# A change to a kernel

A Trainium2 kernel in raw Bass. Each change is traced through the code before it is run; then its result is given, and at the end why.

## The inputs

From the reference program:

~~~python
kernel_name = 'mk_perceiver_d1_seqx_r8_52d259'
~~~

The reference program's inputs, by name, type and shape:

~~~text
x: float32 [16, 32, 128]
ctx_1024: float32 [16, 512, 128]
mask_BxS2_bf1: bool [16, 512]
L0_xattn_ln1_s: float32 [128]
L0_xattn_ln1_b: float32 [128]
L0_xattn_lnc_s: float32 [128]
L0_xattn_lnc_b: float32 [128]
L0_xattn_Wq: float32 [128, 1024]
L0_xattn_Wkv: float32 [128, 2048]
L0_xattn_null_kv: float32 [2, 64]
L0_xattn_Wo: float32 [1024, 128]
L0_xattn_lno_s: float32 [128]
L0_xattn_lno_b: float32 [128]
L0_attn_w_qkv: float32 [128, 384]
L0_attn_b_qkv: float32 [384]
L0_attn_w_out: float32 [128, 128]
L0_attn_b_out: float32 [128]
L0_ffn_gate_w: float32 [128, 8]
L0_ffn_dense_1_w: float32 [8, 512, 128]
L0_ffn_dense_1_b: float32 [8, 512]
L0_ffn_dense_2_w: float32 [8, 128, 256]
L0_ffn_dense_2_b: float32 [8, 128]
~~~

## The kernel

This version passes the check below. Parts that the changes do not touch are left out, as marked.

~~~python
from contextlib import ExitStack
import concourse.bass as bass
from concourse import mybir
ALU = mybir.AluOpType
ACT = mybir.ActivationFunctionType
AX = mybir.AxisListType
F32 = mybir.dt.float32
I32 = mybir.dt.int32
BF16 = mybir.dt.bfloat16
U8 = mybir.dt.uint8
P = 128
B, N, C = 16, 32, 128
M = 512
H, D = 16, 64
GB = P // N
G = B // GB
T = M // P
HG = H // GB
KC = H * D // P
LD = C // 16
LR = 32 // LD
LJ = N + 1
PADS = 64 - N
E = 8
EB = 4
PASS = ((range(0, G - 1), slice(0, (G - 1) * P)), (range(G - 1, G), slice((G - 1) * P, G * P)))
BODY_STEPS = 54
POOL_STEPS = 33
SCALE = H ** -0.5
BIG = 3e38
MAGIC = 0x5F3759DF
V_LN1S, V_LN1B, V_LNCS, V_LNCB, V_BQ, V_BK, V_BV, V_NK, V_NV = range(9)
V_B1 = 9
V_N = V_B1 + E * 4
K_ID, K_R, K_V, K_IOTA = 0, P, P + LR, 2 * P + LR
K_COLS = K_IOTA + E
def at(t, i):
    return t[i] if isinstance(i, int) else t[bass.ds(i, 1)].squeeze(0)
def col(t, i):
    return t[:, i] if isinstance(i, int) else t[:, bass.ds(i, 1)].squeeze(1)
class Chain:
    def __init__(self, eng, sem):
        self.eng, self.sem, self.n, self.base = eng, sem, 0, 0
    def link(self, ins):
        ins.then_inc(self.sem, 1)
        self.n += 1
        self.eng.wait_ge(self.sem, self.base + self.n)
    def loop(self, it, per_body):
        self.start = self.n
        self.base = it * per_body
        self.per_body = per_body
    def end(self, times):
        assert self.n - self.start == self.per_body, (self.n - self.start, self.per_body)
        self.n += (times - 1) * self.per_body
        self.base = 0
def inv_sqrt(eng, link, tmp, out, var, eps, n, stt):
    v, a = (t[:, 0:n] for t in tmp)
    link(eng.tensor_scalar(v, var, eps, None, ALU.add))
    link(eng.tensor_scalar(out.bitcast(I32), v.bitcast(I32), -0.5, float(MAGIC), ALU.mult, ALU.add))
    for _ in range(3):
        link(eng.tensor_tensor(a, out, out, ALU.mult))
        if stt:
            link(eng.scalar_tensor_tensor(a, a, -0.5, v, ALU.mult, ALU.mult))
            link(eng.scalar_tensor_tensor(out, a, 1.5, out, ALU.add, ALU.mult))
        else:
            link(eng.tensor_tensor(a, a, v, ALU.mult))
            link(eng.tensor_scalar(a, a, -0.5, 1.5, ALU.mult, ALU.add))
            link(eng.tensor_tensor(out, out, a, ALU.mult))
def perceiver(nc, x, ctx_in, mask, vec, rows, const, wqT, wkT, wvT, wv, wo, wqkv, wout, gate, w1, w2, b2, out):
    with ExitStack() as ctx:
        def sb(name, shape, dt=F32):
            return ctx.enter_context(nc.sbuf_tensor(name, shape, dt))
        def ps(name, shape=(P, 512)):
            return ctx.enter_context(nc.psum_tensor(name, list(shape), F32))
        def sem(name):
            return ctx.enter_context(nc.semaphore(name))
        X = sb("X", [P, G, C])
        VEC = sb("VEC", [P, V_N])
        ROWS = sb("ROWS", [P, 3, C])
        CON = sb("CON", [P, K_COLS])
# ... lines 81 to 89 left out
        CTX = sb("CTX", [P, B, T, C])
        MK8 = sb("MK8", [P, B, M], U8)
        MB = sb("MB", [P, 2, M], BF16)
        A = sb("A", [P, H, C])
        Bm = sb("Bm", [P, H, C])
        U = sb("U", [P, P])
        NVW = sb("NVW", [P, C])
# ... lines 97 to 101 left out
        SNR = sb("SNR", [P, B, N])
        rowtmp = sb("rowtmp", [P, G, C])
        NC = sb("NC", [P, GB, T, C])
        cnT = sb("cnT", [P, 2, M])
        QK = sb("QK", [P, GB, H, N])
        SM = sb("SM", [P, GB, HG, M])
        PT = sb("PT", [P, T, M])
        AC = sb("AC", [P, H, P])
        PNR = sb("PNR", [P, GB, N])
        PNT = sb("PNT", [P, P])
# ... lines 112 to 137 left out
        XR = sb("XR", [P, GB, LR, N])
# ... lines 139 to 143 left out
        SL = sb("SL", [P, 16, LJ])
        PL = sb("PL", [P, 16, N])
        PLT = sb("PLT", [P, 4, P])
# ... lines 147 to 163 left out
        gp2 = sb("gp2", [P, G])
        gwT = sb("gwT", [E, G * P])
        b1g = sb("b1g", [P, E, 2])
        b1v = sb("b1v", [P, E, 2])
        W1s = [sb(f"W1s{i}", [P, 2, 2, P]) for i in range(EB)]
        W2s = [sb(f"W2s{i}", [P, 2, C]) for i in range(EB)]
        for b in range(0, 2 * (E - EB), 2):
            W1s.append(CTX[:, b, :, :].rearrange("p (v i) m -> p v i m", v=2))
            W2s.append(CTX[:, b + 1, 0:2, :])
        hg, hv = [SM[:, 2 * i, 0:2, :] for i in range(2)], [SM[:, 2 * i, 2:4, :] for i in range(2)]
        hs, hT = [SM[:, 2 * i + 1, 0:2, :] for i in range(2)], [SM[:, 2 * i + 1, 2:4, :] for i in range(2)]
        pS = [ps("pS0"), ps("pS1")]
        pP = [ps("pP0"), ps("pP1")]
        pA, pC = ps("pA"), ps("pC")
        pM = [ps("pM0"), ps("pM1")]
        ld_x, ld_vec, ld_con, ld_rows = sem("ld_x"), sem("ld_vec"), sem("ld_con"), sem("ld_rows")
        ld_wq, ld_wk, ld_wvT, ld_wv, ld_wo = sem("ld_wq"), sem("ld_wk"), sem("ld_wvT"), sem("ld_wv"), sem("ld_wo")
        ld_ctx = [sem(f"ld_ctx{g}") for g in range(G)]
        ld_mask = sem("ld_mask")
        ld_loc, ld_wl = sem("ld_loc"), sem("ld_wl")
# ... lines 184 to 201 left out
        qk_ready, qk_copied = sem("qk_ready"), sem("qk_copied")
        scores_ready, shift_ready, exp_done = sem("scores_ready"), sem("shift_ready"), sem("exp_done")
        probs_normed = sem("probs_normed")
        probsT_ready, pt_copied = sem("probsT_ready"), sem("pt_copied")
        pv_ready, ac_copied, pnT_ready = sem("pv_ready"), sem("ac_copied"), sem("pnT_ready")
        out_ready, out_copied = sem("out_ready"), sem("out_copied")
        l_xn, l_xT, l_xTc = sem("l_xn"), sem("l_xT"), sem("l_xTc")
        l_q, l_k, l_v = sem("l_q"), sem("l_k"), sem("l_v")
        l_kc, l_vc = sem("l_kc"), sem("l_vc")
        pad_ready = sem("pad_ready")
        l_s, l_sub, l_exp, l_p, l_pT, l_pTc = (sem("l_s"), sem("l_sub"), sem("l_exp"), sem("l_p"), sem("l_pT"),
                                               sem("l_pTc"))
        l_s1 = sem("l_s1")
        l_o, l_oc, l_y, l_yc = sem("l_o"), sem("l_oc"), sem("l_y"), sem("l_yc")
        f_n, f_T, f_Tc, f_g, f_gc, f_gd, f_ge, f_w, f_wT, f_wTc, f_b, done = (
            sem(f"f_{n}") for n in ("n", "T", "Tc", "g", "gc", "gd", "ge", "w", "wT", "wTc", "b", "done"))
        e_h, e_hc, e_sg, e_hT, e_y, e_yc = (sem(f"e_{n}") for n in ("h", "hc", "sg", "hT", "y", "yc"))
        x1_ready, x2_ready, st_out = sem("x1_ready"), sem("x2_ready"), sem("st_out")
        def passed(eng, i):
            if not isinstance(i, int):
                eng.sem_inc(wait_passed[eng.engine], 1)
        ident = CON[:, K_ID:K_ID + P]
        block = ctx.enter_context(nc.Block())
        @block.sync
        def _(sp):
            sp.dma_start(X[:, :, :], x.rearrange("(g p) c -> p g c", p=P)).then_inc(ld_x, 16)
            sp.dma_start(VEC[:, :], vec).then_inc(ld_vec, 16)
            sp.dma_start(CON[:, :], const).then_inc(ld_con, 16)
            sp.dma_start(WqT[:, :, :], wqT.rearrange("(k p) c -> p k c", p=P)).then_inc(ld_wq, 16)
            sp.dma_start(WkT[:, :, :], wkT.rearrange("(k p) c -> p k c", p=P)).then_inc(ld_wk, 16)
            for g in range(G):
                sp.dma_start(CTX[:, GB * g:GB * (g + 1), :, :],
                             ctx_in[GB * g * M:GB * (g + 1) * M, :].rearrange("(b p t) c -> p b t c", p=P, t=T)
                             ).then_inc(ld_ctx[g], 16)
                if g == 0:
                    sp.dma_start(Wv[:, :], wv).then_inc(ld_wv, 16)
                    sp.dma_start(WvT[:, :, :], wvT.rearrange("(k p) c -> p k c", p=P)).then_inc(ld_wvT, 16)
                    sp.dma_start(Wo[:, :, :], wo.rearrange("(k p) c -> p k c", p=P)).then_inc(ld_wo, 16)
            sp.dma_start(ROWS[:, :, :], rows.broadcast_to([P, 3, C])).then_inc(ld_rows, 16)
            sp.dma_start(Wqkv[:, :], wqkv).then_inc(ld_loc, 16)
            sp.dma_start(Wout[:, :], wout).then_inc(ld_loc, 16)
            sp.dma_start(Gate[:, :], gate).then_inc(ld_loc, 16)
            sp.dma_start(B2[:, :], b2).then_inc(ld_loc, 16)
            for e in range(E):
                if e == EB:
                    sp.wait_ge(ctx_normed, 2 * GB)
                sp.dma_start(W1s[e][:, :, :, :], w1[e]).then_inc(ld_e[e], 16)
                sp.dma_start(W2s[e][:, :, :], w2[e]).then_inc(ld_e[e], 16)
            sp.wait_ge(done, 1)
            sp.dma_start(out.rearrange("(g p) c -> p g c", p=P), X[:, :, :]).then_inc(st_out, 16)
            sp.wait_ge(st_out, 16)
        @block.gpsimd
        def _(pool):
# ... lines 255 to 257 left out
            def mask_bias(b, k):
                pool.tensor_copy(MB[:, k, :], col(MK8, b)).then_inc(mask_copied, 1)
                pool.wait_ge(mask_copied, b + 1)
                passed(pool, b)
                pool.tensor_scalar(MB[:, k, :], MB[:, k, :], BIG, -BIG, ALU.mult, ALU.add).then_inc(mask_ready, 1)
            ch = Chain(pool, pool_step)
            def link(ins):
                ch.link(ins)
                passed(pool, ch.base)
            def ctx_inv(k, pairs):
                c = slice(k * T, (k + 2) * T)
                pool.wait_ge(moments_ready, pairs)
                passed(pool, pairs)
                inv_sqrt(pool, link, (cn_v, cn_a), crs[:, c], cmv[:, c, 1], 1e-6, 2 * T, False)
                link(pool.tensor_tensor(cnm[:, c], cmv[:, c, 0], crs[:, c], ALU.mult))
                pool.tensor_scalar(cnm[:, c], cnm[:, c], -1.0, None, ALU.mult).then_inc(inv_ready, 1)
            def out_norm(g):
                xr = col(X, g)
# ... lines 276 to 279 left out
                link(pool.tensor_tensor(y1[:, :], y1[:, :], ROWS[:, 1, :], ALU.add))
                pool.tensor_tensor(xr, xr, y1[:, :], ALU.add).then_inc(x1_ready, 1)
            pool.wait_ge(ld_mask, 16)
            mask_bias(0, 0)
            mask_bias(1, 1)
            def masks(b):
                for k in range(2):
                    pool.wait_ge(masked, (b + k - 1) * HG)
                    mask_bias(b + k, k)
            def body(it, first=False):
                masks(it * GB + 2)
                ctx_inv(0, it * 2 + 1)
                if not first:
                    out_norm(it - 1)
                masks(it * GB + 4)
                ctx_inv(2, it * 2 + 2)
# ... lines 296 to 305 left out
        def _(act):
            act.dma_start(MK8[:, :, :].rearrange("p b m -> p (b m)"), mask.broadcast_to([P, B * M])).then_inc(ld_mask, 16)
            def copy_cT(b, k, first=False):
# ... lines 309 to 311 left out
                act.activation(cnT[:, k % 2, :], pC[:, :], ACT.Identity, bias=VEC[:, V_LNCB:V_LNCB + 1],
                               scale=VEC[:, V_LNCS:V_LNCS + 1]).then_inc(cT_copied, 1)
            def copy_qk(g, first=False):
                for q in range(HG):
# ... lines 316 to 327 left out
            def copy_pT(b, tiles, first=False):
                for t in tiles:
                    act.wait_ge(probsT_ready, b * T + t + 1)
                    if t == 0 and not first:
                        act.wait_ge(pv_ready, b)
                    act.copy(PT[:, t, :], pP[t % 2][:, :]).then_inc(pt_copied, 1)
            def ctx_apply(g, k):
                if k % 2 == 0:
# ... lines 336 to 340 left out
                ins.then_inc(ctx_normed, 1)
            def copy_ac(b, k, reads=None):
                act.wait_ge(pv_ready, b + 1)
                if reads is not None:
                    act.wait_ge(out_ready, reads)
                act.activation(AC[:, :, N * k:N * k + N], pA[:, :].rearrange("p (h i) -> p h i", h=H), ACT.Identity,
                               bias=VEC[:, V_LNCB:V_LNCB + 1], scale=VEC[:, V_LNCS:V_LNCS + 1]).then_inc(ac_copied, 1)
            def copy_out(g):
                act.wait_ge(out_ready, g + 1)
                act.copy(OUT1[:, :], pC[:, 0:C]).then_inc(out_copied, 1)
            def copy_xgT(g):
                act.wait_ge(l_xT, g + 1)
                act.copy(xgT[:, :], pC[:, 0:P])
                act.copy(XR[:, :, :, :], pC[:, 0:P].rearrange("p (b i) -> p b i", b=GB).unsqueeze(2)
                         .broadcast_to([P, GB, LR, N])).then_inc(l_xTc, 1)
            def local_qk(g):
                act.wait_ge(l_k, g + 1)
                act.activation(qT[:, :], pM[0][:, 0:P], ACT.Identity, bias=qbias[:, :], scale=LD ** -0.5)
                for r in range(LR):
                    ins = act.activation(Kbd[:, :, r, 0:N], pM[0][:, P:2 * P].rearrange("p (b i) -> p b i", b=GB),
                                         ACT.Identity, bias=kbias[:, r:r + 1], scale=CON[:, K_R + r:K_R + r + 1])
                ins.then_inc(l_kc, 1)
            def local_exp(g):
                act.wait_ge(l_sub, g + 1)
                act.activation(SL[:, :, :], SL[:, :, :], ACT.Exp).then_inc(l_exp, 1)
            def copy_plT(g):
                act.wait_ge(l_pT, g + 1)
                act.copy(PLT[:, :, :].rearrange("p a b -> p (a b)"), pM[0][:, :]).then_inc(l_pTc, 1)
# ... lines 369 to 375 left out
            for q in range(H // 4):
                act.wait_ge(wA_ready, q + 1)
                copy_heads(A, (pP, pS), q, wA_copied)
            act.wait_ge(xT_ready, 1)
            act.activation(xnT[:, :], pM[1][:, :], ACT.Identity, bias=VEC[:, V_LN1B:V_LN1B + 1],
                           scale=VEC[:, V_LN1S:V_LN1S + 1]).then_inc(xT_copied, 1)
            act.wait_ge(sn_ready, 1)
            act.copy(sn_pad[:, :], pM[0][:, :]).then_inc(sn_copied, 1)
            copy_qk(0, True)
            copy_cT(0, 0, True)
            for q in range(H // 4):
                act.wait_ge(wB_ready, q + 1)
                copy_heads(Bm, (pP, pM), q, wB_copied)
            exps(0, 0)
            copy_cT(1, 1, True)
# ... lines 391 to 393 left out
            def body(it, first=False, last=False):
                for k in range(GB):
                    b = it * GB + k
                    ahead = HG if k < 2 else HG - 1
                    if not (first and k == 0):
                        copy_ac(b - 1, (k - 1) % GB, it if k == 1 and not first else None)
                    if k == 2 and not first:
                        copy_xgT(it - 1)
                    if not (last and k == GB - 1):
                        exps(b + 1, (k + 1) % GB, range(ahead))
                    if not (first and k == 0 or last and k > 0):
                        ctx_apply(it + (k + 3) // GB, (k + 3) % GB)
                    if k == 0 and not first:
                        copy_out(it - 1)
                    if k == 1 and not last:
                        copy_qk(it + 1)
                    copy_pT(b, (0, 1), first and k == 0)
                    if not (last and k == GB - 1):
                        exps(b + 1, (k + 1) % GB, range(ahead, HG))
                    if k == 2 and not first:
                        local_qk(it - 1)
                    if not (last and k > 0):
                        copy_cT(b + 3, k + 1)
                    copy_pT(b, (2,))
                    if k == 3 and not first:
                        copy_plT(it - 1)
                    copy_pT(b, (3,))
                    if k == 2 and not first:
                        local_exp(it - 1)
            act.wait_ge(pad_ready, 1)
            body(0, first=True)
            with act.Fori(1, G - 1) as it:
                body(it)
            body(G - 1, last=True)
            copy_ac(B - 1, GB - 1)
            copy_out(G - 1)
            def copy_fnT(p):
                act.wait_ge(f_T, p + 1)
                act.copy(fnT[:, PASS[p][1]], (pA, pC)[p][:, 0:len(PASS[p][0]) * P]).then_inc(f_Tc, 1)
            def gelu(n):
                toks = PASS[0][1]
                for i in range(2):
                    act.wait_ge(e_hc, n * 2 + i + 1)
                    act.activation(hs[n % 2][:, i, toks], hg[n % 2][:, i, toks], ACT.Gelu_apprx_sigmoid).then_inc(e_sg, 1)
            def gelu2(n, odd):
                toks = PASS[1][1]
                act.wait_ge(e_hc, n * 2 + 2)
                act.activation(hs[odd][:, :, toks], hg[odd][:, :, toks], ACT.Gelu_apprx_sigmoid).then_inc(e_sg, 2)
            def gate_exp(p):
                act.wait_ge(f_gd, p + 1)
                gs = slice(PASS[p][0][0], PASS[p][0][-1] + 1)
                act.activation(gp2[:, gs], gd[:, gs], ACT.Exp).then_inc(f_ge, 1)
            copy_fnT(0)
            gelu(0)
            copy_xgT(G - 1)
            gate_exp(0)
            gelu(1)
            local_qk(G - 1)
            gelu(2)
            gelu(3)
            local_exp(G - 1)
            gelu(4)
            gelu(5)
            copy_plT(G - 1)
            gelu(6)
            gelu(7)
            copy_fnT(1)
            gate_exp(1)
            gelu2(E, 0)
            gelu2(E + 1, 1)
            act.wait_ge(f_wT, 1)
            act.copy(gwT[:, :], pM[0][0:E, :]).then_inc(f_wTc, 1)
            with act.Fori(1, E // 2) as it:
                for odd in range(2):
                    gelu2(it * 2 + E + odd, odd)
        @block.tensor
        def _(pe):
            def head_products(L, R, banks, q, done):
                for a in range(2):
                    for e in range(2):
                        ins = pe.matmul(banks[q % 2][e][:, a * C:(a + 1) * C], L[64 * e:64 * e + 64, 2 * q + a, :],
                                        R[64 * e:64 * e + 64, 2 * q + a, :], start=True, stop=True)
                ins.then_inc(done, 1)
            pe.wait_ge(ld_wq, 16)
# ... lines 478 to 482 left out
            for q in range(H // 4):
                if q >= 2:
                    pe.wait_ge(wA_copied, q - 1)
                head_products(WqT, WkT, (pP, pS), q, wA_ready)
            pe.wait_ge(x_normed, 1)
            pe.wait_ge(ld_con, 16)
# ... lines 489 to 509 left out
            def scores(b, k, g, quartets=range(HG), first=False):
# ... lines 511 to 514 left out
                for q in quartets:
                    if not (first and q < 2):
                        pe.wait_ge(masked, b * HG + q - 1)
                    pe.matmul(pS[q % 2][:, :], QK[:, k, 4 * q:4 * q + 4, :].rearrange("p h i -> p (h i)"),
                              cnT[:, k % 2, :], start=True, stop=True).then_inc(scores_ready, 1)
            def probs_T(b, k, t, first=False):
# ... lines 521 to 594 left out
            def local_pT(g):
                pe.wait_ge(l_p, g + 1)
                for r in range(4):
                    ins = pe.transpose(pM[0][:, r * P:(r + 1) * P],
                                       PL[:, 4 * r:4 * r + 4, :].rearrange("p h j -> p (h j)"), ident)
                ins.then_inc(l_pT, 1)
            def local_pv(g):
                pe.wait_ge(l_pTc, g + 1)
                passed(pe, g)
                for b in range(GB):
                    for r in range(4):
                        ins = pe.matmul(pM[1][32 * r:32 * r + 32, N * b:N * b + N], Vbd[:, b, 32 * r:32 * r + 32],
                                        PLT[:, r, N * b:N * b + N], start=True, stop=True)
                ins.then_inc(l_o, 1)
            def local_out(g):
                pe.wait_ge(l_oc, g + 1)
                pe.matmul(pM[1][:, P:2 * P], oT[:, :], Wout[:, :], start=True, stop=True).then_inc(l_y, 1)
            def body(it, first=False, last=False):
                for k in range(GB):
                    b = it * GB + k
                    if not (last and k >= GB - 2):
                        scores(b + 2, (k + 2) % GB, it + (k + 2) // GB, range(0, 2))
                    probs_T(b, k, 0, first and k == 0)
                    if not (last and k >= GB - 2):
                        scores(b + 2, (k + 2) % GB, it + (k + 2) // GB, range(2, HG))
                    if k == 0 and not first:
                        project(it - 1, b + 3)
                    if k == 1 and not last:
                        qk(it + 1)
                    if k == 2 and not first:
                        local_qkv(it - 1)
                    probs_T(b, k, 1, first and k == 0)
                    if not (last and k > 0):
                        if k == 0 and not first:
                            pe.wait_ge(out_copied, it)
                        if k == 2 and not first:
                            pe.wait_ge(l_xTc, it)
                        ctx_T(b + 3, (k + 3) % GB)
                    probs_T(b, k, 2)
                    pv(b, k, 0, first and k == 0)
                    if k == 3 and not first:
                        local_pT(it - 1)
                    probs_T(b, k, 3)
                    pv(b, k, 1)
                    if k == 2 and not first:
                        local_scores(it - 1)
                    if k == 3 and not first:
                        local_pv(it - 1)
                    pv(b, k, 2)
                    if k == 3 and not first:
                        local_out(it - 1)
                    pv(b, k, 3)
                    if k == 1 and not first:
                        local_T(it - 1, B if last else b + 4)
# ... lines 649 to 654 left out
            def gate(p):
                groups, toks = PASS[p]
                bank = (pA, pC)[p]
                pe.wait_ge(f_n, p + 1)
                for i, g in enumerate(groups):
                    ins = pe.transpose(bank[:, i * P:(i + 1) * P], fn[:, g, :], ident)
                ins.then_inc(f_T, 1)
                pe.wait_ge(f_Tc, p + 1)
                for i, g in enumerate(groups):
                    ins = pe.matmul(bank[:, 384 + i * E:384 + (i + 1) * E], fnT[:, g * P:(g + 1) * P], Gate[:, :],
                                    start=True, stop=True)
                ins.then_inc(f_g, 1)
            def hidden(n):
                pe.wait_ge(ld_e[n], 32)
                for i in range(2):
                    if n:
                        pe.wait_ge(e_hc, n * 2 + i - 1)
                    for v in range(2):
                        ins = pe.matmul((pS, pP)[i][v][:, PASS[0][1]], W1s[n][:, v, i, :], fnT[:, PASS[0][1]],
                                        start=True, stop=True)
                    ins.then_inc(e_h, 1)
            def hidden2(n):
                pe.wait_ge(e_hc, max(n - 1, E) * 2)
                for i in range(2):
                    for v in range(2):
                        ins = pe.matmul((pS, pP)[n % 2][v][:, i * P:(i + 1) * P], W1s[n - E][:, v, i, :],
                                        fnT[:, PASS[1][1]], start=True, stop=True)
                ins.then_inc(e_h, 2)
            def down(p, n):
                pe.wait_ge(e_hT, n * 2 + 2)
                if n:
                    pe.wait_ge(e_yc, n - p * (n > E))
                if n == 0 or n == E + 1:
                    pe.wait_ge(f_gc, p + 1)
                bank = pC if p and n % 2 else pA
                for g in PASS[p][0]:
                    for i in range(2):
                        ins = pe.matmul(bank[:, g * C:(g + 1) * C], hT[n % 2][:, i, g * P:(g + 1) * P],
                                        W2s[n % E][:, i, :], start=(i == 0), stop=(i == 1))
                ins.then_inc(e_y, 1)
            pe.wait_ge(ac_copied, B)
            gate(0)
# ... lines 697 to 704 left out
            hidden(3)
            down(0, 2)
            local_scores(G - 1)
            hidden(4)
            down(0, 3)
            hidden(5)
            down(0, 4)
            local_pT(G - 1)
            hidden(6)
            down(0, 5)
            local_pv(G - 1)
            hidden(7)
            local_out(G - 1)
            down(0, 6)
            gate(1)
            hidden2(E)
            down(0, E - 1)
            for e in range(1, E):
                hidden2(E + e)
                if e == 3:
                    pe.wait_ge(f_w, 2)
                    for g in range(G):
                        ins = pe.transpose(pM[0][0:E, g * P:(g + 1) * P], gw[:, g, :], ident)
                    ins.then_inc(f_wT, 1)
                if e == 5:
                    pe.wait_ge(f_wTc, 1)
                    for g in range(G):
                        ins = pe.matmul(pM[1][:, g * C:(g + 1) * C], gwT[:, g * P:(g + 1) * P], B2[:, :],
                                        start=True, stop=True)
                    ins.then_inc(f_b, 1)
                down(1, E + e - 1)
            down(1, 2 * E - 1)
        @block.vector
        def _(dve):
# ... lines 739 to 760 left out
            dve.wait_ge(blk_zero, 3)
            place(NKblk, lambda e, kp: VEC[64 * e:64 * e + 64, V_NK:V_NK + 1].broadcast_to([64, 4]), nk_placed)
            dve.wait_ge(ld_x, 16)
            link(norm_rows(lambda g: rowtmp[:, g, :], lambda g: X[:, g, :], 1e-5, G))
            norm_rows(lambda g: rowtmp[:, g, :], lambda g: rowtmp[:, g, :], 1e-6, G).then_inc(x_normed, 1)
            def ctx_stats(g, k):
                passed(dve, g)
                for t in range(T):
                    src = CTX[:, GB * g + k, t, :] if isinstance(g, int) else col(CTX, g * GB + k)[:, t, :]
                    ins = dve.bn_stats(cstat[:, k * T + t, :], src)
                return ins
# ... lines 772 to 795 left out
            def mask_max(b, k):
# ... lines 797 to 807 left out
                dve.scalar_tensor_tensor(snm[:, k, :], null, SCALE, negm[:, k, :], ALU.mult,
                                         ALU.add).then_inc(shift_ready, 1)
            def sums(b, k):
                dve.wait_ge(exp_done, (b + 1) * (HG + 1))
# ... lines 812 to 817 left out
            def local_norm1(g):
                dve.wait_ge(out_copied, g + 1)
                passed(dve, g)
                link(dve.bn_stats(ostat[:, :], OUT1[:, :]))
                passed(dve, g)
                link(dve.bn_aggr(omv[:, :], ostat[:, :]))
                inv_sqrt(dve, link, (nt_v, nt_a), ors[:, :], omv[:, 1:2], 1e-6, 1, True)
                dve.sem_inc(out_inv, 1)
            def local_norm2(g):
                xr = col(X, g)
                dve.wait_ge(x1_ready, g + 1)
                norm_rows(lambda _: xg[:, :], lambda _: xr, 1e-5, 1).then_inc(l_xn, 1)
            def local_v(g):
                dve.wait_ge(l_v, g + 1)
                dve.tensor_tensor(Vbd[:, :, :], pM[1][:, :].rearrange("p (b c) -> p b c", b=GB),
                                  CON[:, K_V:K_V + C].unsqueeze(1).broadcast_to([P, GB, C]), ALU.mult).then_inc(l_vc, 1)
            def local_max(g):
                dve.wait_ge(l_s1, g * 2 + 2)
                views = [pM[i][:, 0:2 * LR * LJ].rearrange("p (h j) -> p h j", j=LJ) for i in range(2)]
                for i in range(2):
                    ins = dve.tensor_reduce(lmax[:, 8 * i:8 * i + 8], views[i], AX.X, ALU.max)
                link(ins)
                for i in range(2):
                    ins = dve.tensor_tensor(SL[:, 8 * i:8 * i + 8, :], views[i],
                                            lmax[:, 8 * i:8 * i + 8].unsqueeze(2).broadcast_to([P, 8, LJ]),
                                            ALU.subtract)
                ins.then_inc(l_sub, 1)
            def local_probs(g):
                dve.wait_ge(l_exp, g + 1)
                link(dve.tensor_scalar(SL[:, :, N:LJ], SL[:, :, N:LJ], float(PADS), None, ALU.mult))
                link(dve.tensor_reduce(lden[:, :], SL[:, :, :], AX.X, ALU.add))
                link(dve.reciprocal(lrec[:, :], lden[:, :]))
                dve.tensor_tensor(PL[:, :, :], SL[:, :, 0:N], lrec[:, :].unsqueeze(2).broadcast_to([P, 16, N]),
                                  ALU.mult).then_inc(l_p, 1)
            def local_o(g):
                dve.wait_ge(l_o, g + 1)
                dve.tensor_scalar(oT[:, :], pM[1][:, 0:P], VEC[:, V_BV:V_BV + 1], None, ALU.add).then_inc(l_oc, 1)
            def local_add(g):
                xr = col(X, g)
                dve.wait_ge(l_y, g + 1)
                link(dve.tensor_tensor(xr, xr, pM[1][:, P:2 * P], ALU.add))
                link(dve.tensor_tensor(xr, xr, ROWS[:, 2, :], ALU.add))
            mask_max(0, 0)
            first_norm(2)
            mask_max(1, 1)
            sums(0, 0)
            for g in range(1, G):
                dve.wait_ge(ld_ctx[g], 16)
            dve.wait_ge(ld_rows, 16)
            dve.tensor_scalar(qbias[:, :], VEC[:, V_BQ:V_BQ + 1], LD ** -0.5, None, ALU.mult)
            link(dve.tensor_scalar(kbias[:, :], CON[:, K_R:K_R + LR], VEC[:, V_BK:V_BK + 1], None, ALU.mult))
            for b in range(GB):
                ins = dve.tensor_copy(Kbd[:, b, :, N], kbias[:, :])
            ins.then_inc(pad_ready, 1)
            def body(it, first=False, last=False):
                for k in range(GB):
                    b = it * GB + k
                    if not (last and k >= GB - 2):
                        mask_max(b + 2, (k + 2) % GB)
                    if k == 2 and not first:
                        local_v(it - 1)
                    if k == 3 and not first:
                        local_probs(it - 1)
                    if k == GB - 1:
                        if not first:
                            dve.wait_ge(out_ready, it)
                        dve.transpose(PNT[:, :], PNR[:, :, :].rearrange("p k g -> p (k g)")).then_inc(pnT_ready, 1)
                        dve.wait_ge(pnT_ready, it + 1)
                    if not last and k == 0:
                        ctx_moments(it + 1, 0).then_inc(moments_ready, 1)
                    if not (last and k == GB - 1):
                        sums(b + 1, (k + 1) % GB)
                    if k == 1 and not first:
                        local_norm2(it - 1)
                    if not last and k == 1:
                        ctx_moments(it + 1, 2).then_inc(moments_ready, 1)
                    if k == 0 and not first:
                        local_norm1(it - 1)
                    if k == 2 and not first:
                        local_max(it - 1)
                    if k == 3 and not first:
                        local_o(it - 1)
                        local_add(it - 1)
# ... lines 901 to 906 left out
            def ffn_norm(groups):
                norm_rows(lambda i: fn[:, groups[i], :], lambda i: X[:, groups[i], :], 1e-5,
                          len(groups)).then_inc(f_n, 1)
            def gate_best(p):
                gs = slice(PASS[p][0][0], PASS[p][0][-1] + 1)
                n = gs.stop - gs.start
                dve.wait_ge(f_g, p + 1)
                ins = dve.tensor_copy(gt[:, gs, :].rearrange("p g e -> p (g e)"), (pA, pC)[p][:, 384:384 + n * E])
                ins.then_inc(f_gc, 1)
                dve.wait_ge(f_gc, p + 1)
                def first_best(src, m, one_hot):
                    link(dve.tensor_reduce(m[:, gs], src[:, gs, :], AX.X, ALU.max))
                    link(dve.tensor_tensor(g_a[:, gs, :], src[:, gs, :], over_experts(m, gs), ALU.is_equal))
                    link(dve.tensor_tensor(g_a[:, gs, :], g_a[:, gs, :],
                                           CON[:, K_IOTA:K_IOTA + E].unsqueeze(1).broadcast_to([P, n, E]), ALU.mult))
                    link(dve.tensor_reduce(gi[:, gs], g_a[:, gs, :], AX.X, ALU.max))
                    link(dve.tensor_tensor(one_hot[:, gs, :], g_a[:, gs, :], over_experts(gi, gs), ALU.is_equal))
                first_best(gt, gm1, g_is1)
                link(dve.scalar_tensor_tensor(g_rest[:, gs, :], g_is1[:, gs, :], -BIG, gt[:, gs, :], ALU.mult, ALU.add))
                first_best(g_rest, gm2, g_is2)
                dve.tensor_tensor(gd[:, gs], gm2[:, gs], gm1[:, gs], ALU.subtract).then_inc(f_gd, 1)
            def over_experts(t, gs):
                return t[:, gs].unsqueeze(2).broadcast_to([P, gs.stop - gs.start, E])
            def gate_weights(p):
                gs = slice(PASS[p][0][0], PASS[p][0][-1] + 1)
                dve.wait_ge(f_ge, p + 1)
                link(dve.tensor_scalar(gp1[:, gs], gp2[:, gs], 1.0, None, ALU.add))
                link(dve.reciprocal(gp1[:, gs], gp1[:, gs]))
                link(dve.tensor_tensor(gp2[:, gs], gp2[:, gs], gp1[:, gs], ALU.mult))
                link(dve.tensor_tensor(g_is1[:, gs, :], g_is1[:, gs, :], over_experts(gp1, gs), ALU.mult))
                link(dve.tensor_tensor(g_is2[:, gs, :], g_is2[:, gs, :], over_experts(gp2, gs), ALU.mult))
                dve.tensor_tensor(gw[:, gs, :], g_is1[:, gs, :], g_is2[:, gs, :], ALU.add).then_inc(f_w, 1)
                dve.wait_ge(f_w, p + 1)
            def clip(n):
                toks = PASS[0][1]
                for i in range(2):
                    dve.wait_ge(e_h, n * 2 + i + 1)
                    if i == 0 and n >= 2:
                        dve.wait_ge(e_hT, n * 2 - 2)
                    dve.tensor_scalar(hg[n % 2][:, i, toks], (pS, pP)[i][0][:, toks], b1g[:, n, i:i + 1], 9.0, ALU.add,
                                      ALU.min)
                    dve.tensor_scalar(hv[n % 2][:, i, toks], (pS, pP)[i][1][:, toks], b1v[:, n, i:i + 1], -8.0,
                                      ALU.add, ALU.max).then_inc(e_hc, 1)
            def clip2(n, e, odd):
                toks = PASS[1][1]
                dve.wait_ge(e_h, n * 2 + 2)
                dve.wait_ge(e_hT, n * 2 - 2)
                for i in range(2):
                    bank = slice(i * P, (i + 1) * P)
                    dve.tensor_scalar(hg[odd][:, i, toks], (pS, pP)[odd][0][:, bank], col(b1g, e)[:, i:i + 1], 9.0,
                                      ALU.add, ALU.min)
                    dve.tensor_scalar(hv[odd][:, i, toks], (pS, pP)[odd][1][:, bank], col(b1v, e)[:, i:i + 1], -8.0,
                                      ALU.add, ALU.max).then_inc(e_hc, 1)
            def swiglu(n):
                toks = PASS[0][1]
                dve.wait_ge(e_hc, n * 2 + 2)
                for i in range(2):
                    dve.wait_ge(e_sg, n * 2 + i + 1)
                    if i == 0 and n >= 2:
                        dve.wait_ge(e_y, n - 1)
                    dve.scalar_tensor_tensor(hT[n % 2][:, i, toks], hv[n % 2][:, i, toks], 10.0, hs[n % 2][:, i, toks],
                                             ALU.min, ALU.mult).then_inc(e_hT, 1)
            def swiglu2(n, odd):
                toks = PASS[1][1]
                dve.wait_ge(e_sg, n * 2 + 2)
                dve.wait_ge(e_y, n - 1)
                dve.scalar_tensor_tensor(hT[odd][:, :, toks], hv[odd][:, :, toks], 10.0, hs[odd][:, :, toks],
                                         ALU.min, ALU.mult).then_inc(e_hT, 2)
            def add_expert(p, n, e, bank=pA):
                dve.wait_ge(e_y, n + 1)
                if not (isinstance(n, int) and n == 0):
                    dve.wait_ge(e_yc, n)
                for g in PASS[p][0]:
                    ins = dve.scalar_tensor_tensor(X[:, g, :], bank[:, g * C:(g + 1) * C],
                                                   col(gw.rearrange("p g e -> p e g"), e)[:, g:g + 1], X[:, g, :],
                                                   ALU.mult, ALU.add)
                ins.then_inc(e_yc, 1)
            def expert_step(e):
                clip(e)
                add_expert(0, e - 1, e - 1)
                swiglu(e)
            ffn_norm(PASS[0][0])
            b1 = VEC[:, V_B1:V_B1 + 4 * E].rearrange("p (e v i) -> p e v i", v=2, i=2)
            dve.tensor_copy(b1g[:, :, :], b1[:, :, 0, :])
            link(dve.tensor_scalar(b1v[:, :, :], b1[:, :, 1, :], 1.0, None, ALU.add))
            local_norm1(G - 1)
            clip(0)
            local_norm2(G - 1)
            swiglu(0)
            gate_best(0)
            clip(1)
            gate_weights(0)
            add_expert(0, 0, 0)
            swiglu(1)
            local_v(G - 1)
            expert_step(2)
            expert_step(3)
            local_max(G - 1)
            expert_step(4)
            local_probs(G - 1)
            expert_step(5)
            expert_step(6)
            local_o(G - 1)
            clip(E - 1)
            local_add(G - 1)
            ffn_norm(PASS[1][0])
            add_expert(0, E - 2, E - 2)
            swiglu(E - 1)
            gate_best(1)
            clip2(E, 0, 0)
            add_expert(0, E - 1, E - 1)
            gate_weights(1)
            clip2(E + 1, 1, 1)
            swiglu2(E, 0)
            with dve.Fori(0, E // 2 - 1) as it:
                for j in range(2):
                    e = it * 2 + 1 + j
                    clip2(e + E + 1, e + 1, j)
                    swiglu2(e + E, 1 - j)
                    add_expert(1, e + E - 1, e - 1, (pA, pC)[j])
            swiglu2(2 * E - 1, 1)
            add_expert(1, 2 * E - 2, E - 2, pA)
            add_expert(1, 2 * E - 1, E - 1, pC)
            dve.wait_ge(e_yc, 2 * E)
            dve.wait_ge(f_b, 1)
            dve.tensor_tensor(X[:, :, :].rearrange("p g c -> p (g c)"), X[:, :, :].rearrange("p g c -> p (g c)"),
                              pM[1][:, :], ALU.add).then_inc(done, 1)
def kernel(**inputs):
    import numpy as np
    import concourse.bacc as bacc
    from concourse.bass_utils import run_bass_kernel_spmd as run
    a = {n: np.asarray(v) for n, v in inputs.items()}
    wq, wkv, wo = a["L0_xattn_Wq"], a["L0_xattn_Wkv"], a["L0_xattn_Wo"]
    nk, nv = a["L0_xattn_null_kv"]
    bqkv = a["L0_attn_b_qkv"].reshape(3, C)
    b1 = a["L0_ffn_dense_1_b"].reshape(E, 2, P, 2).transpose(2, 0, 3, 1).reshape(P, 4 * E)
    vec = np.concatenate([np.stack([a["L0_xattn_ln1_s"], a["L0_xattn_ln1_b"], a["L0_xattn_lnc_s"], a["L0_xattn_lnc_b"],
                                    bqkv[0], bqkv[1], bqkv[2], np.concatenate([nk, nk]), np.concatenate([nv, nv])],
                                   axis=1), b1], axis=1)
    rows = np.stack([a["L0_xattn_lno_s"], a["L0_xattn_lno_b"], a["L0_attn_b_out"]])[None]
    ch = np.arange(P)
    const = np.zeros((P, K_COLS), np.float32)
    const[:, K_ID:K_ID + P] = np.eye(P)
    const[:, K_R:K_R + LR] = (ch[:, None] // LD) % LR == np.arange(LR)[None]
    const[:, K_V:K_V + C] = ch[:, None] // N == (ch[None] // LD) % LR
    const[:, K_IOTA:K_IOTA + E] = E - np.arange(E)
    w1 = a["L0_ffn_dense_1_w"].reshape(E, 2, P, 2, C).transpose(0, 4, 3, 1, 2)
# ... lines 1054 to 1063 left out
    aps = [nc.dram_tensor(n, v.shape, mybir.dt.from_np(v.dtype), kind="ExternalInput").ap() for n, v in arrays.items()]
    out = nc.dram_tensor("out_dram", (B * N, C), F32, kind="ExternalOutput").ap()
# ... lines 1066 to 1069 left out
~~~

## The check

Each version is built for the chip and then run in the instruction-level simulator with its race detector on. The run must end, and the outputs must be finite and agree with the reference within bounds. A version can fail by a data race, a semaphore race, a deadlock, NaN or inf, wrong values, a read of memory that it has not written, or a refusal by the build. The simulator fills memory that was never written with NaN and refuses most reads of bytes that still belong to an earlier tile.

## Change 1, to the kernel above

~~~diff
--- before.py
+++ after.py
@@ -1,4 +1,5 @@
 from contextlib import ExitStack
+from math import exp
 import concourse.bass as bass
 from concourse import mybir
 ALU = mybir.AluOpType
@@ -27,6 +28,8 @@
 BODY_STEPS = 54
 POOL_STEPS = 33
 SCALE = H ** -0.5
+ALPHA, LIMIT = 1.702, 9.0
+TOP = LIMIT / (1 + exp(-ALPHA * LIMIT))
 BIG = 3e38
 MAGIC = 0x5F3759DF
 V_LN1S, V_LN1B, V_LNCS, V_LNCB, V_BQ, V_BK, V_BV, V_NK, V_NV = range(9)
@@ -170,8 +173,7 @@
         for b in range(0, 2 * (E - EB), 2):
             W1s.append(CTX[:, b, :, :].rearrange("p (v i) m -> p v i m", v=2))
             W2s.append(CTX[:, b + 1, 0:2, :])
-        hg, hv = [SM[:, 2 * i, 0:2, :] for i in range(2)], [SM[:, 2 * i, 2:4, :] for i in range(2)]
-        hs, hT = [SM[:, 2 * i + 1, 0:2, :] for i in range(2)], [SM[:, 2 * i + 1, 2:4, :] for i in range(2)]
+        hs, hv, hT = ([SM[:, 2 * i + j // 2, j % 2 * 2:j % 2 * 2 + 2, :] for i in range(2)] for j in range(3))
         pS = [ps("pS0"), ps("pS1")]
         pP = [ps("pP0"), ps("pP1")]
         pA, pC = ps("pA"), ps("pC")
@@ -215,7 +217,7 @@
         l_o, l_oc, l_y, l_yc = sem("l_o"), sem("l_oc"), sem("l_y"), sem("l_yc")
         f_n, f_T, f_Tc, f_g, f_gc, f_gd, f_ge, f_w, f_wT, f_wTc, f_b, done = (
             sem(f"f_{n}") for n in ("n", "T", "Tc", "g", "gc", "gd", "ge", "w", "wT", "wTc", "b", "done"))
-        e_h, e_hc, e_sg, e_hT, e_y, e_yc = (sem(f"e_{n}") for n in ("h", "hc", "sg", "hT", "y", "yc"))
+        e_h, e_act, e_clip, e_hT, e_y, e_yc = (sem(f"e_{n}") for n in ("h", "act", "clip", "hT", "y", "yc"))
         x1_ready, x2_ready, st_out = sem("x1_ready"), sem("x2_ready"), sem("st_out")
         def passed(eng, i):
             if not isinstance(i, int):
@@ -430,42 +432,53 @@
             def copy_fnT(p):
                 act.wait_ge(f_T, p + 1)
                 act.copy(fnT[:, PASS[p][1]], (pA, pC)[p][:, 0:len(PASS[p][0]) * P]).then_inc(f_Tc, 1)
-            def gelu(n):
+            def activate(n):
                 toks = PASS[0][1]
+                if n >= 2:
+                    act.wait_ge(e_hT, n * 2 - 2)
                 for i in range(2):
-                    act.wait_ge(e_hc, n * 2 + i + 1)
-                    act.activation(hs[n % 2][:, i, toks], hg[n % 2][:, i, toks], ACT.Gelu_apprx_sigmoid).then_inc(e_sg, 1)
-            def gelu2(n, odd):
+                    act.wait_ge(e_h, n * 2 + i + 1)
+                    act.activation(hs[n % 2][:, i, toks], (pS, pP)[i][0][:, toks], ACT.Gelu_apprx_sigmoid,
+                                   bias=b1g[:, n, i:i + 1])
+                    act.activation(hv[n % 2][:, i, toks], (pS, pP)[i][1][:, toks], ACT.Identity,
+                                   bias=b1v[:, n, i:i + 1]).then_inc(e_act, 1)
+            def activate2(n, e, odd):
                 toks = PASS[1][1]
-                act.wait_ge(e_hc, n * 2 + 2)
-                act.activation(hs[odd][:, :, toks], hg[odd][:, :, toks], ACT.Gelu_apprx_sigmoid).then_inc(e_sg, 2)
+                act.wait_ge(e_hT, n * 2 - 2)
+                act.wait_ge(e_h, n * 2 + 2)
+                for i in range(2):
+                    bank = slice(i * P, (i + 1) * P)
+                    act.activation(hs[odd][:, i, toks], (pS, pP)[odd][0][:, bank], ACT.Gelu_apprx_sigmoid,
+                                   bias=col(b1g, e)[:, i:i + 1])
+                    act.activation(hv[odd][:, i, toks], (pS, pP)[odd][1][:, bank], ACT.Identity,
+                                   bias=col(b1v, e)[:, i:i + 1]).then_inc(e_act, 1)
             def gate_exp(p):
                 act.wait_ge(f_gd, p + 1)
                 gs = slice(PASS[p][0][0], PASS[p][0][-1] + 1)
                 act.activation(gp2[:, gs], gd[:, gs], ACT.Exp).then_inc(f_ge, 1)
             copy_fnT(0)
-            gelu(0)
+            activate(0)
             copy_xgT(G - 1)
             gate_exp(0)
-            gelu(1)
+            activate(1)
             local_qk(G - 1)
-            gelu(2)
-            gelu(3)
+            activate(2)
+            activate(3)
             local_exp(G - 1)
-            gelu(4)
-            gelu(5)
+            activate(4)
+            activate(5)
             copy_plT(G - 1)
-            gelu(6)
-            gelu(7)
+            activate(6)
+            activate(7)
             copy_fnT(1)
             gate_exp(1)
-            gelu2(E, 0)
-            gelu2(E + 1, 1)
+            activate2(E, 0, 0)
+            activate2(E + 1, 1, 1)
             act.wait_ge(f_wT, 1)
             act.copy(gwT[:, :], pM[0][0:E, :]).then_inc(f_wTc, 1)
             with act.Fori(1, E // 2) as it:
                 for odd in range(2):
-                    gelu2(it * 2 + E + odd, odd)
+                    activate2(it * 2 + E + odd, it * 2 + odd, odd)
         @block.tensor
         def _(pe):
             def head_products(L, R, banks, q, done):
@@ -668,13 +681,13 @@
                 pe.wait_ge(ld_e[n], 32)
                 for i in range(2):
                     if n:
-                        pe.wait_ge(e_hc, n * 2 + i - 1)
+                        pe.wait_ge(e_act, n * 2 + i - 1)
                     for v in range(2):
                         ins = pe.matmul((pS, pP)[i][v][:, PASS[0][1]], W1s[n][:, v, i, :], fnT[:, PASS[0][1]],
                                         start=True, stop=True)
                     ins.then_inc(e_h, 1)
             def hidden2(n):
-                pe.wait_ge(e_hc, max(n - 1, E) * 2)
+                pe.wait_ge(e_act, max(n - 1, E) * 2)
                 for i in range(2):
                     for v in range(2):
                         ins = pe.matmul((pS, pP)[n % 2][v][:, i * P:(i + 1) * P], W1s[n - E][:, v, i, :],
@@ -711,16 +724,18 @@
             down(0, 4)
             local_pT(G - 1)
             hidden(6)
+            local_pv(G - 1)
             down(0, 5)
-            local_pv(G - 1)
+            local_out(G - 1)
             hidden(7)
-            local_out(G - 1)
             down(0, 6)
             gate(1)
             hidden2(E)
             down(0, E - 1)
+            hidden2(E + 1)
             for e in range(1, E):
-                hidden2(E + e)
+                if e < E - 1:
+                    hidden2(E + e + 1)
                 if e == 3:
                     pe.wait_ge(f_w, 2)
                     for g in range(G):
@@ -937,40 +952,26 @@
                 link(dve.tensor_tensor(g_is2[:, gs, :], g_is2[:, gs, :], over_experts(gp2, gs), ALU.mult))
                 dve.tensor_tensor(gw[:, gs, :], g_is1[:, gs, :], g_is2[:, gs, :], ALU.add).then_inc(f_w, 1)
                 dve.wait_ge(f_w, p + 1)
-            def clip(n):
+            def swiglu(n):
                 toks = PASS[0][1]
                 for i in range(2):
-                    dve.wait_ge(e_h, n * 2 + i + 1)
-                    if i == 0 and n >= 2:
-                        dve.wait_ge(e_hT, n * 2 - 2)
-                    dve.tensor_scalar(hg[n % 2][:, i, toks], (pS, pP)[i][0][:, toks], b1g[:, n, i:i + 1], 9.0, ALU.add,
-                                      ALU.min)
-                    dve.tensor_scalar(hv[n % 2][:, i, toks], (pS, pP)[i][1][:, toks], b1v[:, n, i:i + 1], -8.0,
-                                      ALU.add, ALU.max).then_inc(e_hc, 1)
-            def clip2(n, e, odd):
-                toks = PASS[1][1]
-                dve.wait_ge(e_h, n * 2 + 2)
-                dve.wait_ge(e_hT, n * 2 - 2)
+                    dve.wait_ge(e_act, n * 2 + i + 1)
+                    dve.tensor_scalar(hv[n % 2][:, i, toks], hv[n % 2][:, i, toks], 1 - LIMIT, 1 + LIMIT, ALU.max,
+                                      ALU.min).then_inc(e_clip, 1)
                 for i in range(2):
-                    bank = slice(i * P, (i + 1) * P)
-                    dve.tensor_scalar(hg[odd][:, i, toks], (pS, pP)[odd][0][:, bank], col(b1g, e)[:, i:i + 1], 9.0,
-                                      ALU.add, ALU.min)
-                    dve.tensor_scalar(hv[odd][:, i, toks], (pS, pP)[odd][1][:, bank], col(b1v, e)[:, i:i + 1], -8.0,
-                                      ALU.add, ALU.max).then_inc(e_hc, 1)
-            def swiglu(n):
-                toks = PASS[0][1]
-                dve.wait_ge(e_hc, n * 2 + 2)
-                for i in range(2):
-                    dve.wait_ge(e_sg, n * 2 + i + 1)
+                    dve.wait_ge(e_clip, n * 2 + i + 1)
                     if i == 0 and n >= 2:
                         dve.wait_ge(e_y, n - 1)
-                    dve.scalar_tensor_tensor(hT[n % 2][:, i, toks], hv[n % 2][:, i, toks], 10.0, hs[n % 2][:, i, toks],
+                    dve.scalar_tensor_tensor(hT[n % 2][:, i, toks], hs[n % 2][:, i, toks], TOP, hv[n % 2][:, i, toks],
                                              ALU.min, ALU.mult).then_inc(e_hT, 1)
             def swiglu2(n, odd):
                 toks = PASS[1][1]
-                dve.wait_ge(e_sg, n * 2 + 2)
+                dve.wait_ge(e_act, n * 2 + 2)
+                dve.tensor_scalar(hv[odd][:, :, toks], hv[odd][:, :, toks], 1 - LIMIT, 1 + LIMIT, ALU.max,
+                                  ALU.min).then_inc(e_clip, 2)
+                dve.wait_ge(e_clip, n * 2 + 2)
                 dve.wait_ge(e_y, n - 1)
-                dve.scalar_tensor_tensor(hT[odd][:, :, toks], hv[odd][:, :, toks], 10.0, hs[odd][:, :, toks],
+                dve.scalar_tensor_tensor(hT[odd][:, :, toks], hs[odd][:, :, toks], TOP, hv[odd][:, :, toks],
                                          ALU.min, ALU.mult).then_inc(e_hT, 2)
             def add_expert(p, n, e, bank=pA):
                 dve.wait_ge(e_y, n + 1)
@@ -981,47 +982,42 @@
                                                    col(gw.rearrange("p g e -> p e g"), e)[:, g:g + 1], X[:, g, :],
                                                    ALU.mult, ALU.add)
                 ins.then_inc(e_yc, 1)
-            def expert_step(e):
-                clip(e)
-                add_expert(0, e - 1, e - 1)
-                swiglu(e)
             ffn_norm(PASS[0][0])
             b1 = VEC[:, V_B1:V_B1 + 4 * E].rearrange("p (e v i) -> p e v i", v=2, i=2)
             dve.tensor_copy(b1g[:, :, :], b1[:, :, 0, :])
             link(dve.tensor_scalar(b1v[:, :, :], b1[:, :, 1, :], 1.0, None, ALU.add))
             local_norm1(G - 1)
-            clip(0)
+            gate_best(0)
+            swiglu(0)
             local_norm2(G - 1)
-            swiglu(0)
-            gate_best(0)
-            clip(1)
             gate_weights(0)
+            swiglu(1)
             add_expert(0, 0, 0)
-            swiglu(1)
             local_v(G - 1)
-            expert_step(2)
-            expert_step(3)
+            swiglu(2)
+            add_expert(0, 1, 1)
+            swiglu(3)
+            add_expert(0, 2, 2)
             local_max(G - 1)
-            expert_step(4)
+            swiglu(4)
+            add_expert(0, 3, 3)
             local_probs(G - 1)
-            expert_step(5)
-            expert_step(6)
+            swiglu(5)
+            add_expert(0, 4, 4)
             local_o(G - 1)
-            clip(E - 1)
+            swiglu(6)
+            add_expert(0, 5, 5)
             local_add(G - 1)
             ffn_norm(PASS[1][0])
-            add_expert(0, E - 2, E - 2)
-            swiglu(E - 1)
+            swiglu(7)
+            add_expert(0, 6, 6)
             gate_best(1)
-            clip2(E, 0, 0)
-            add_expert(0, E - 1, E - 1)
+            add_expert(0, 7, 7)
             gate_weights(1)
-            clip2(E + 1, 1, 1)
             swiglu2(E, 0)
             with dve.Fori(0, E // 2 - 1) as it:
                 for j in range(2):
                     e = it * 2 + 1 + j
-                    clip2(e + E + 1, e + 1, j)
                     swiglu2(e + E, 1 - j)
                     add_expert(1, e + E - 1, e - 1, (pA, pC)[j])
             swiglu2(2 * E - 1, 1)
~~~

### Trace

1. Hunks in order.
 - Import of `exp`; new constants `ALPHA`, `LIMIT`, `TOP`.
 - SM views: `hg` is gone. `hs` = SM[2i, 0:2], `hv` = SM[2i, 2:4], `hT` = SM[2i+1, 0:2].
 - Semaphores: `e_hc` and `e_sg` become `e_act` and `e_clip`.
 - ACT: `gelu`/`gelu2` become `activate`/`activate2`. They read banks pS/pP and biases `b1g`/`b1v`, and write `hs` and `hv`.
 - PE: `hidden`/`hidden2` wait on `e_act`. `local_pv` and `local_out` move earlier. `hidden2(E + 1)` is hoisted, and the loop issues `hidden2(E + e + 1)`.
 - DVE: `clip`/`clip2` are removed, `swiglu` clamps `hv` itself, and the call order changes.

2. Views. For i=0, j//2 and j%2*2 give hs [0, 0:2], hv [0, 2:4], hT [1, 0:2]. For i=1 the first index is 2 or 3. GB = 4, so 3 is in range. The views are disjoint and SM does not grow.

3. Arithmetic. Old gate: x = min(h+b, 9), then the sigmoid gelu. New: gelu first, then min with TOP = 9·sigmoid(1.702·9). For x at or above 9 the gelu is at least TOP; below 9 it stays under TOP. Old value clamp: max -8, min 10. New: `1 - LIMIT` = -8 and `1 + LIMIT` = 10. The values agree.

4. Operands. ACT reads PSUM and writes fp32 SBUF, with [P,1] biases; the Trainium skill's ScalarE page allows a per-partition pointer bias. DVE `tensor_scalar` with two immediates in place on SBUF is legal. `col(b1g, e)[:, i:i + 1]` was used the same way as a DVE scalar operand. No shape changes.

5. Buffer reuse in pass 0. `activate(n)` overwrites parity n%2 after `e_hT` >= 2n-2, which is both increments of `swiglu(n-2)`, the last reader of hs and hv. For n=2 that is 2; for n=7 it is 12. PE reuse of pS for i=0 waits `e_act` >= 2n-1, the first increment of `activate(n-1)`, placed after both reads of that pair; ACT is strict FIFO. hT reuse waits `e_y` >= n-1. These close.

6. Who writes the biases before ACT reads them? They used to be read by DVE, which also wrote them. DVE now runs `ffn_norm(PASS[0][0])`, whose last instruction increments `f_n`, and only afterwards `dve.tensor_copy(b1g[:, :, :], b1[:, :, 0, :])` with no increment, then `link(dve.tensor_scalar(b1v...` on DVE's own chain semaphore. On ACT: `copy_fnT(0)` waits `f_T` >= 1, then `activate(0)` waits `e_h` >= 1 and reads `b1g[:, 0, 0:1]` and `b1v[:, 0, 0:1]`. Those come from PE: `gate(0)` waits `f_n` >= 1 and `f_Tc` >= 1, then `hidden(0)` waits `ld_e[0]` >= 32. Every DVE link in that path is `f_n` = 1, which precedes both bias writes.

7. Could an unprinted PE line (697 to 704) supply the order before `hidden(0)`? The next DVE signal to PE after the bias writes is `l_xn`, in `local_norm2(G - 1)`. In the passing code DVE ran `clip(0)`, which waits `e_h` >= 1, before `local_norm2(G - 1)`. A PE wait for that `l_xn` ahead of `hidden(0)` would have deadlocked that code, so none stands there. `local_norm1` signals only the chain and `out_inv`, for Pool; its consequence `x1_ready` is waited on by DVE in the printed lines. `gate_best(0)` increments `f_gc`, which `down(0, 0)` waits on, also after `hidden(0)` because it needs `e_hT` >= 2. The bias write and the ACT read stay unordered: a data race on `b1g` and `b1v` at `activate(0)`.

8. Pass 0 waits after the reorder. `swiglu(0)` needs `e_act` 2, from `activate(0)`, which needs no later DVE work. `copy_xgT(G - 1)` needs `l_xT`, after `local_norm2`, after `swiglu(0)`: fine. `gate_exp(0)` needs `f_gd` from `gate_best(0)`, earlier. `local_exp(G - 1)` needs `l_sub`: DVE reaches `local_max` after `e_y` 3, and `down(0, 2)` follows `hidden(3)`, which needs `e_act` 6. Fine. `local_pv` needs `copy_plT`, after `activate(5)`, after `hidden(5)`. `local_out` needs `local_o`, which follows only `e_y` 5. `hidden(7)` needs `e_act` 14 from `activate(6)`. All progress.

9. Pass 1 start. `hidden2(8)` waits 16, from `activate(7)`. `hidden2(9)` waits max(8,8)·2 = 16 and uses pP, free since `activate(7)`. ACT then does `activate2(8)` (`e_act` 18) and `activate2(9)` (20), and stands at `act.wait_ge(f_wT, 1)`; `activate2(10)` comes only in the loop after it.

10. PE loop. e=1: `hidden2(10)` waits 18, met. e=2: `hidden2(11)` waits 20, met. e=3: `hidden2(12)` waits max(11, 8)·2 = 22, and only afterwards come the transposes with `ins.then_inc(f_wT, 1)`. `e_act` reaches 22 through `activate2(10)`, which sits behind `f_wT` >= 1. PE waits for ACT and ACT for PE. Previously e=3 issued `hidden2(11)`, and its `e_hc` came from DVE, which did not stand behind `f_wT`. This cycle holds on every schedule.

11. The clamp inside `swiglu`: `e_clip` rises 2n+1, 2n+2 and the second loop waits for those values; `swiglu2` adds 2. DVE alone increments and waits. The removed `clip` waits on `e_hT` are carried by `activate`.

12. Ranking. Two faults stand: the unordered bias read in the first `activate(0)`, and the `f_wT`/`e_act` cycle in pass 1. Both lie in the waits themselves and neither depends on input values. The bias access executes well before PE reaches e=3, and the simulator runs with its race detector on, so the race should be reported first. The deadlock is the alternative outcome if the detector lets the biases through.

Verdict before the run: it fails with a data race (chance of passing: 2 in 100).

### Result

The version failed with a data race.

~~~text
RaceCondition: Single-core race (core 0)
READ(b1g) without proper synchronization with prior op WRITE(b1g) which is DVE instruction #658, but this READ is only synchronized with DVE instructions through #657.
Prior Instruction I-3539 : DVE TensorCopy out=[dt.float32@b1g_set:[[16, 128], [1, 16]]] in=[dt.float32@VEC_set+9:[[41, 128], [4, 8], [1, 2]]] 
Current Instruction I-1024 : ACT Activation wait:S[e_h]>=1 out=[dt.float32@SM_set:[[8192, 128], [1, 384]]] in=[dt.float32@pS0_set:[[512, 128], [1, 384]], dt.float32@b1g_set:[[16, 128], [1, 1]], 1, 0] func=ActivationFunctionType.Gelu_apprx_sigmoid 
~~~

## Trying a fix

Step 6 found this race. `I-3539`, DVE #658, is the `tensor_copy` into `b1g`; `I-1024` is the gelu of `activate(0)`, ordered only through #657 by `f_n`. Both bias writes must precede `f_n`. Step 10's `f_wT`/`e_act` cycle needs the transposes one iteration earlier.

~~~diff
--- before.py
+++ after.py
@@ -737,5 +737,5 @@
                 if e < E - 1:
                     hidden2(E + e + 1)
-                if e == 3:
+                if e == 2:
                     pe.wait_ge(f_w, 2)
                     for g in range(G):
@@ -983,8 +983,8 @@
                                                    ALU.mult, ALU.add)
                 ins.then_inc(e_yc, 1)
-            ffn_norm(PASS[0][0])
             b1 = VEC[:, V_B1:V_B1 + 4 * E].rearrange("p (e v i) -> p e v i", v=2, i=2)
             dve.tensor_copy(b1g[:, :, :], b1[:, :, 0, :])
             link(dve.tensor_scalar(b1v[:, :, :], b1[:, :, 1, :], 1.0, None, ALU.add))
+            ffn_norm(PASS[0][0])
             local_norm1(G - 1)
             gate_best(0)
~~~

The increment of `f_n` now follows both bias writes and reaches ACT through PE's `f_T` and `e_h`. At e=2, `hidden2(11)` needs only `e_act` 20, so the transposes raise `f_wT` before `hidden2(12)` needs 22. `f_w` 2 precedes the `swiglu2(8)` that `down(1, 8)` awaited, so no new cycle appears. Chain counts are unchanged. Left-out lines and other reorderings of the change remain the main risk. Chance of passing: 88 in 100.

The patched version passed the check.

The run confirms that the patched version passes; it was not run on a chip. The patch cures the fault and keeps the change; the two bias writes now stand ahead of `ffn_norm(PASS[0][0])`. "Both bias writes must precede `f_n`" is too strong: an increment on the second write, or on a later DVE instruction ahead of `swiglu(0)`, would do if ACT's chain waits for it ahead of `activate(0)`. The `e == 2` hunk was not tested alone, and transposes placed before `hidden2(12)` within e=3 would also serve.

## Why change 1 failed

The rule comes from the message and the code: an ACT read needs a semaphore chain from an increment at or after the DVE write. In the original kernel DVE wrote the biases and, after the `link` on `b1v`, read them itself in `clip` and `clip2`.

The patch rests on the Trainium skill's strict FIFO for VectorE. The skill says engines synchronize only through semaphores, so the order is missing on a chip too, where stale bias bytes could be read.

The trace in hindsight. The forecast was right, by the real cause: step 6 decided it.

Step 7 has one false statement: "The next DVE signal to PE after the bias writes is `l_xn`". In the failing version `gate_best(0)` and its `f_gc` come before `local_norm2(G - 1)`, and so does `e_hT` from `swiglu(0)`. The conclusion stands, since `down(0, 0)` needs both after `hidden(0)`. Step 7 argued over the left-out lines 697 to 704; the message settles that doubt.

Step 10's cycle recounts correctly: `hidden2(12)` waits for 22, while `e_act` stops at 20 before `f_wT`. It was not run. The patched version lacks it: the transposes moved to `e == 2`, ahead of `hidden2(12)`.

To carry over. When a change moves the reads of a buffer from the engine that wrote it to another engine, follow the new reader's wait chain back to the last increment of the writing engine that it covers, and check that this increment is on the buffer's write, on a later compute instruction of that engine, or behind a wait or an explicit drain of that engine that covers the write. When it also moves the increments that PE waits for onto a queue that itself waits for PE, recount the waits in the hoisted loop.
